# A change to a kernel

A Trainium2 kernel in raw Bass. Each change is traced through the code before it is run; then its result is given, and at the end why.

## The inputs

From the reference program:

~~~python
kernel_name = 'mk_adaln_d1_jaxref_r8_b8add2'
~~~

The reference program's inputs, by name, type and shape:

~~~text
L0_attn_x: float32 [8, 512, 128]
L0_attn_W_in: float32 [256, 128]
L0_attn_conv_w: float32 [128, 3]
L0_attn_W_x: float32 [96, 128]
L0_attn_W_dt: float32 [128, 64]
L0_attn_b_dt: float32 [128]
L0_attn_A_log: float32 [128, 16]
L0_attn_D_param: float32 [128]
L0_attn_W_C: float32 [128, 16]
L0_attn_W_out: float32 [128, 128]
L0_ffn_gate_w: float32 [2, 128]
L0_ffn_w1: float32 [2, 128, 512]
L0_ffn_b1: float32 [2, 512]
L0_ffn_w2: float32 [2, 512, 128]
L0_ffn_b2: float32 [2, 128]
L0_ffn_sw1: float32 [128, 512]
L0_ffn_sb1: float32 [512]
L0_ffn_sw2: float32 [512, 128]
L0_ffn_sb2: float32 [128]
L0_c: float32 [8, 128]
L0_wmod: float32 [128, 768]
~~~

## The kernel

This version passes the check below. Parts that the changes do not touch are left out, as marked.

~~~python
from contextlib import ExitStack
import numpy as np
import concourse.bass as bass
from concourse import mybir
FP32 = mybir.dt.float32
FP32R = mybir.dt.float32r
BF16 = mybir.dt.bfloat16
ALU = mybir.AluOpType
ACT = mybir.ActivationFunctionType
AX = mybir.AxisListType.X
BATCH, T, D = 8, 512, 128
STATES, RANK, HIDDEN, EXPERTS = 16, 64, 512, 2
NETS = EXPERTS + 1
CHUNKS = T // 128
HCH = HIDDEN // 128
TILES = NETS * HCH
PER_UNIT = 2
UNITS = STATES // PER_UNIT
ADDS = UNITS - 1
HALF = 32
LN_EPS, DT_EPS, GATE_FLOOR = 1e-5, 1e-5, 0.25
RING = 4
G_RING = 3
COLS = {}
_at = 0
for _name, _n in (("conv", 3), ("b_dt", 1), ("a_log", STATES), ("d", 1), ("b1", TILES), ("b2", NETS),
                  ("c", BATCH), ("gate", EXPERTS)):
    COLS[_name] = (_at, _at + _n)
    _at += _n
N_COLS = _at
SLOT_TILES = [[2], [3, 4], [5], [6, 7], [8], [9, 10], [11], [0, 1]]
assert sorted(sum(SLOT_TILES, [])) == list(range(TILES))
MISC_ORDER = [("mask", -2), ("c", -1), ("o", -1), ("dt", 1), ("x2t", -1), ("b", 1), ("xn2t", -1), ("gate", -1)]
def adaln_kernel(nc, x, xT, cols, wsq, wmod, wlow, w1, w2, sel, ident, outT):
    ctx = ExitStack()
    with ctx:
        def sb(name, shape, dt=FP32):
            return ctx.enter_context(nc.sbuf_tensor(name, shape, dt))
        def sem(name):
            return ctx.enter_context(nc.semaphore(name))
        cols_sb = sb("cols_sb", [128, N_COLS])
        wsq_sb = sb("wsq_sb", [128, 4 * D])
        wmod_sb = sb("wmod_sb", [128, 6 * D])
        wlow_sb = sb("wlow_sb", [RANK, 4 * D])
        w1_sb = sb("w1_sb", [128, NETS, HIDDEN])
        w2_sb = sb("w2_sb", [128, NETS, HCH, D])
        w1_high = sb("w1_high", [128, HIDDEN], FP32R)
        w1_low = sb("w1_low", [128, HIDDEN], FP32R)
        sel_in = sb("sel_in", [128, STATES])
        ident_sb = sb("ident_sb", [128, 128])
        ident_bf = sb("ident_bf", [128, 128], BF16)
        sel_sb = sb("sel_sb", [128, STATES, 128], FP32R)
        m_dt = sb("m_dt", [128, D])
        m_c = sb("m_c", [128, D])
# ... lines 55 to 59 left out
        mod = sb("mod", [128, 6, BATCH])
# ... lines 61 to 65 left out
        def col(name, i=0, n=1):
            return cols_sb[:, COLS[name][0] + i:COLS[name][0] + i + n]
# ... lines 68 to 86 left out
        x2_norm, x2_tok = x_norm[:, 0], x_tok[:, 0]
# ... lines 88 to 97 left out
        b_var = sb("b_var", [128, CHUNKS])
        b_rstd = sb("b_rstd", [128, CHUNKS])
        mean_two = sb("mean_two", [128, CHUNKS])
        neg_mean = sb("neg_mean", [128, CHUNKS])
        b_shift = sb("b_shift", [128, CHUNKS])
        h2 = sb("h2", [128, NETS, T])
        h2_high = sb("h2_high", [128, T], FP32R)
        h2_low = sb("h2_low", [128, T], FP32R)
        g_max = sb("g_max", [128, CHUNKS])
        g_sub = sb("g_sub", [128, CHUNKS, EXPERTS])
        g_exp = sb("g_exp", [128, CHUNKS, EXPERTS])
        g_den = sb("g_den", [128, CHUNKS])
        g_inv = sb("g_inv", [128, CHUNKS])
        g_prob = sb("g_prob", [128, CHUNKS, EXPERTS])
        g_first = sb("g_first", [128, CHUNKS], BF16)
        g_ring = sb("g_ring", [128, G_RING, T])
        net_sb = sb("net_sb", [128, T])
        out_sb = sb("out_sb", [128, T])
        bank = ctx.enter_context(nc.psum_tensor("bank", [128, 8, 512], FP32))
        misc = bank[:, 7, :]
        net_out = bank[:, 6, :]
        ld_cols, ld_wsq, ld_wmod, ld_wlow = sem("ld_cols"), sem("ld_wsq"), sem("ld_wmod"), sem("ld_wlow")
        ld_w1, ld_w2, ld_sel, ld_ident, ld_xT = sem("ld_w1"), sem("ld_w2"), sem("ld_sel"), sem("ld_ident"), sem("ld_xT")
# ... lines 121 to 131 left out
        dt_act, dt_relu, dt_done, u_done = sem("dt_act"), sem("dt_relu"), sem("dt_done"), sem("u_done")
# ... lines 133 to 136 left out
        x2t_mm, b_stats_done, b_mv_done = sem("x2t_mm"), sem("b_stats_done"), sem("b_mv_done")
        x2_tok_done = sem("x2_tok_done")
        b_var_done, b_rstd_done, b_norm_done = sem("b_var_done"), sem("b_rstd_done"), sem("b_norm_done")
        xn2t_mm, h2_done = sem("xn2t_mm"), sem("h2_done")
        gate_mm, gate_dve, gate_exp = sem("gate_mm"), sem("gate_dve"), sem("gate_exp")
        mask_mm, first_done, second_done = sem("mask_mm"), sem("first_done"), sem("second_done")
        net_scaled, h2_low_done = sem("net_scaled"), sem("h2_low_done")
        w1_high_done, w1_low_done = sem("w1_high_done"), sem("w1_low_done")
        hid_mm, hid_done, net_mm = sem("hid_mm"), sem("hid_done"), sem("net_mm")
        out_done, stored = sem("out_done"), sem("stored")
        MISC_FREED = {"b": (b_lo, 1, 1), "gate": (gate_dve, 6, 2), "c": (cs_done, 1, 1), "o": (attn_done, 1, 1),
                      "mask": (first_done, 1, 1), "dt": (dt_act, 3, 1), "x2t": (x2_tok_done, 1, 1),
                      "xn2t": (h2_done, 2, 2)}
        def seq(tile, b):
            return tile[:, bass.ds(b * T, T)]
        def settled(eng):
            eng.wait_ge(consts_set, 4)
        def units_released(i, k):
            k -= RING
            if k < 0:
                i, k = i - 1, k + UNITS
            return ADDS * i + max(k, 1)
        def stages(i):
            if not isinstance(i, int):
                return dict.fromkeys(("prepare", "scan", "mix", "experts"), True)
            return {n: 0 <= i + o < BATCH for n, o in
                    (("prepare", 1), ("scan", 0), ("mix", -1), ("experts", -2))}
        FIRST_LOOPED, END_LOOPED = 3, BATCH - 1
        GROUPS = [(0, 1), (1, 2), (2, 4), (4, 6), (6, 8)]
        assert GROUPS[-1][1] == BATCH
        def run_steps(eng, step):
            for i in range(FIRST_LOOPED):
                step(i, i % 2)
            with eng.Fori(0, (END_LOOPED - FIRST_LOOPED) // 2) as q:
                for half in range(2):
                    step(FIRST_LOOPED + half + 2 * q, (FIRST_LOOPED + half) % 2)
            for i in range(END_LOOPED, BATCH + 2):
                step(i, i % 2)
        block = ctx.enter_context(nc.Block())
        @block.sync
        def _(sp):
            x_v = x.rearrange("b (c p) d -> p b c d", p=128)
            for (first, end), loaded in zip(GROUPS, ld_x):
                sp.dma_start(x_tok[:, first:end], x_v[:, first:end]).then_inc(loaded, 16)
                if first == 0:
                    sp.dma_start(ident_sb[:], ident).then_inc(ld_ident, 16)
                    sp.dma_start(wsq_sb[:], wsq).then_inc(ld_wsq, 16)
            sp.dma_start(wlow_sb[:], wlow).then_inc(ld_wlow, 16)
            sp.dma_start(x_res[:], xT).then_inc(ld_xT, 16)
            sp.dma_start(w1_sb[:], w1).then_inc(ld_w1, 16)
            sp.dma_start(w2_sb[:], w2).then_inc(ld_w2, 16)
            with sp.Fori(0, BATCH) as b:
                sp.wait_ge(out_done, b + 1)
                sp.dma_start(outT[:, bass.ds(b * T, T)], out_sb[:]).then_inc(stored, 16)
            sp.wait_ge(stored, 16 * BATCH)
        @block.tensor
        def _(pe):
# ... lines 194 to 199 left out
            def transposes(b, par, normalised, count):
                pe.wait_ge(normalised, count)
                if not isinstance(b, int) or b >= 2:
                    pe.wait_ge(a_h_done, b - 1)
                for c in range(CHUNKS):
                    last = nc.tensor.transpose(bank[:, 4 + par, c * 128:(c + 1) * 128], x_norm[:, par, c], ident_sb[:])
                last.then_inc(a_xt_done, 1)
            def project(b, par):
                pe.wait_ge(a_h_done, b + 1)
                if not isinstance(b, int) or b >= 2:
                    pe.wait_ge(conv_done, 2 * b - 2)
                nc.tensor.matmul(bank[:, 6 + par], w_xc, h1[:, par], start=True, stop=True).then_inc(xc_mm, 1)
                if not isinstance(b, int) or b >= 2:
                    pe.wait_ge(zs_done, b - 1)
                nc.tensor.matmul(bank[:, par], w_z, h1[:, par], start=True, stop=True).then_inc(z_mm, 1)
            pe.wait_ge(ld_ident, 16)
            transposes(0, 0, a_norm_done, CHUNKS)
            pe.wait_ge(ld_wlow, 16)
            nc.tensor.matmul(bank[:, 3, 0:D], wlow_sb[:, 0:D], wlow_sb[:, D:2 * D], start=True, stop=True)
            nc.tensor.matmul(bank[:, 3, D:2 * D], wlow_sb[:, 2 * D:3 * D], wlow_sb[:, 3 * D:4 * D],
                             start=True, stop=True).then_inc(low_mm, 1)
            pe.wait_ge(ld_wsq, 16)
            transposes(1, 1, a_norm_done, 2 * CHUNKS)
            project(0, 0)
            def pair(q):
                b = 2 * q + 1
                transposes(b + 1, 0, a_norm_done, CHUNKS * (q + 3))
                project(b, 1)
                transposes(b + 2, 1, a_norm_pool, 2 * (q + 1))
                project(b + 1, 0)
# ... lines 230 to 233 left out
            pe.wait_ge(xs_done, 1)
            nc.tensor.matmul(bank[:, 2], w_b, seq(xs_all, 0), start=True, stop=True).then_inc(b_mm, 1)
            nc.tensor.matmul(bank[:, 3], m_dt[:], seq(xs_all, 0), start=True, stop=True).then_inc(dt_mm, 1)
            pair(BATCH // 2 - 2)
            project(BATCH - 1, 1)
            pe.wait_ge(zs_done, BATCH)
            pe.wait_ge(dt_relu, 1)
            pe.wait_ge(dt_act, 1)
            pe.wait_ge(sel_done, 1)
            pe.wait_ge(ident_done, 1)
            pe.wait_ge(w1_low_done, 1)
            pe.wait_ge(ld_w1, 16)
            pe.wait_ge(ld_w2, 16)
            def misc_free(user, i):
                names = [n for n, _ in MISC_ORDER]
                at = names.index(user)
                if isinstance(i, int):
                    for n, (name, o) in enumerate(MISC_ORDER):
                        done = min(max(i + o + (n < at), 0), BATCH)
                        if done and name != user:
                            s, per, read = MISC_FREED[name]
                            pe.wait_ge(s, per * (done - 1) + read)
                else:
                    name, o = MISC_ORDER[at - 1]
                    s, per, read = MISC_FREED[name]
                    pe.wait_ge(s, per * (i + o - (at == 0)) + read)
            def step(i, par):
                on = stages(i)
                p, j, f = i + 1, i - 1, i - 2
                def hidden(b, t):
                    if t == 0:
                        pe.wait_ge(h2_low_done, b + 1)
                    if t == HCH:
                        pe.wait_ge(first_done, b + 1)
                    if t == 2 * HCH:
                        pe.wait_ge(second_done, b + 1)
                    n = TILES * b + t - 1
                    if not isinstance(b, int) or n > 0:
                        pe.wait_ge(hid_done, n)
                    e, m = divmod(t, HCH)
                    rows = slice(m * 128, (m + 1) * 128)
                    out = bank[:, 4 + t % 2]
                    if e == 0:
                        nc.tensor.matmul(out, w1_high[:, rows], h2_high[:], start=True, stop=False)
                        nc.tensor.matmul(out, w1_low[:, rows], h2_high[:], start=False, stop=False)
                        nc.tensor.matmul(out, w1_high[:, rows], h2_low[:], start=False, stop=True).then_inc(hid_mm, 1)
                    else:
                        nc.tensor.matmul(out, w1_sb[:, e, rows], h2[:, e], start=True, stop=True).then_inc(hid_mm, 1)
                def output(b, t):
                    e, m = divmod(t, HCH)
                    if t == 0 and (not isinstance(b, int) or b > 0):
                        pe.wait_ge(net_scaled, b)
                    pe.wait_ge(hid_done, TILES * b + t + 1)
                    nc.tensor.matmul(net_out, w2_sb[:, e, m], g_ring[:, t % G_RING],
                                     start=(t == 0), stop=(t == TILES - 1)).then_inc(net_mm, 1)
                def experts_tiles(b, k):
                    for t in SLOT_TILES[k]:
                        hidden(b, t)
                        if t:
                            output(b, t - 1)
                    if t == TILES - 1:
                        output(b, t)
                for k in range(UNITS):
                    if on["scan"]:
# ... lines 298 to 300 left out
                        if not isinstance(i, int) or n > 0:
                            pe.wait_ge(scan_done, n)
                        for s in range(PER_UNIT):
                            last = nc.tensor.matmul(bank[:, PER_UNIT * (k % 2) + s], sel_sb[:, PER_UNIT * k + s],
                                                    b_two[:, par], start=True, stop=True)
                        last.then_inc(b_cast, 1)
                    if k == 0 and on["experts"]:
                        misc_free("mask", i)
                        pe.wait_ge(gate_dve, 6 * f + 6)
                        for c in range(CHUNKS):
                            last = nc.tensor.matmul(misc[:, c * 128:(c + 1) * 128],
                                                    g_first[:, c:c + 1].to_broadcast([128, 128]), ident_bf[:],
                                                    start=True, stop=True)
                        last.then_inc(mask_mm, 1)
                    if k == 1 and on["mix"]:
                        misc_free("c", i)
                        nc.tensor.matmul(misc, m_c[:], seq(xs_all, j), start=True, stop=True).then_inc(c_mm, 1)
                    if k == 2 and on["mix"]:
                        misc_free("o", i)
                        pe.wait_ge(y_done, j + 1)
                        nc.tensor.matmul(misc, w_out, y_sb, start=True, stop=True).then_inc(o_mm, 1)
                    if k == 3 and on["prepare"]:
                        if isinstance(i, int) and i == 0:
                            pe.wait_ge(conv_done, 2 * BATCH)
                            pe.wait_ge(xs_done, BATCH)
                        misc_free("dt", i)
                        nc.tensor.matmul(misc, m_dt[:], seq(xs_all, p), start=True, stop=True).then_inc(dt_mm, 1)
                    if k == 4 and on["mix"]:
                        misc_free("x2t", i)
                        pe.wait_ge(x2_done, j + 1)
                        for c in range(CHUNKS):
                            last = nc.tensor.transpose(misc[:, c * 128:(c + 1) * 128], x2_two[:, 1 - par, c], ident_sb[:])
                        last.then_inc(x2t_mm, 1)
                    if k == 5 and on["prepare"]:
                        misc_free("b", i)
                        nc.tensor.matmul(misc, w_b, seq(xs_all, p), start=True, stop=True).then_inc(b_mm, 1)
                    if k == 6 and on["mix"]:
                        misc_free("xn2t", i)
                        pe.wait_ge(b_norm_done, CHUNKS * j + CHUNKS)
                        for c in range(CHUNKS):
                            last = nc.tensor.transpose(misc[:, c * 128:(c + 1) * 128], x2_norm[:, c], ident_sb[:])
                        last.then_inc(xn2t_mm, 1)
                    if k == 7 and on["mix"]:
                        misc_free("gate", i)
                        pe.wait_ge(h2_done, 2 * j + 2)
                        for c in range(CHUNKS):
                            last = nc.tensor.matmul(misc[:, EXPERTS * c:EXPERTS * (c + 1)], h2[:, 0, c * 128:(c + 1) * 128],
                                                    col("gate", 0, EXPERTS), start=True, stop=True)
                        last.then_inc(gate_mm, 1)
                    if k < UNITS - 1 and on["experts"]:
                        experts_tiles(f, k)
                    if k == UNITS - 1 and on["mix"]:
                        experts_tiles(j, k)
            run_steps(pe, step)
        @block.scalar
        def _(act):
            act.dma_start(cols_sb[:], cols).then_inc(ld_cols, 16)
            act.dma_start(wmod_sb[:], wmod).then_inc(ld_wmod, 16)
            act.dma_start(sel_in[:], sel).then_inc(ld_sel, 16)
            act.wait_ge(ld_cols, 16)
            nc.scalar.activation(c_silu[:], col("c", 0, BATCH), ACT.Silu).then_inc(cond_done, 1)
            act.wait_ge(ld_sel, 16)
            nc.scalar.activation(sel_sb[:], sel_in[:].unsqueeze(2).to_broadcast([128, STATES, 128]), ACT.Copy).then_inc(sel_done, 1)
            def modulate(b, par):
                act.wait_ge(a_xt_done, b + 1)
                if not isinstance(b, int) or b >= 2:
                    act.wait_ge(z_mm, b - 1)
                settled(act)
                nc.scalar.activation(h1[:, par], bank[:, 4 + par], ACT.Identity, bias=mod[:, 0, bass.ds(b, 1)],
                                     scale=mod[:, 1, bass.ds(b, 1)]).then_inc(a_h_done, 1)
            def middle_tap_and_z(b, par):
                act.wait_ge(xc_mm, b + 1)
                if not isinstance(b, int) or b >= 2:
                    act.wait_ge(xs_done, b - 1)
                nc.scalar.activation(conv[:, par], bank[:, 6 + par], ACT.Copy, scale=col("conv", 1)).then_inc(conv_mid, 1)
                act.wait_ge(z_mm, b + 1)
                settled(act)
                nc.scalar.activation(seq(zs_all, b), bank[:, par], ACT.Silu).then_inc(zs_done, 1)
            def silu_conv(b, par):
                act.wait_ge(conv_done, 2 * b + 2)
                settled(act)
                nc.scalar.activation(seq(xs_all, b), conv[:, par], ACT.Silu).then_inc(xs_done, 1)
            def split_b(p, par, projected):
                act.wait_ge(b_mm, p + 1)
                nc.scalar.activation(b_two[:, par], projected, ACT.Copy).then_inc(b_hi, 1)
            def dt_parts(p, projected):
                act.wait_ge(dt_mm, p + 1)
                if not isinstance(p, int) or p > 0:
                    act.wait_ge(dt_done, p)
                nc.scalar.activation(dt_pos[:], projected, ACT.Relu, bias=col("b_dt")).then_inc(dt_relu, 1)
                nc.scalar.activation(dt_abs[:], projected, ACT.Abs, bias=col("b_dt")).then_inc(dt_act, 1)
            def dt_logarithm(p):
                act.wait_ge(dt_act, 3 * p + 1)
                nc.scalar.activation(dt_abs[:], dt_abs[:], ACT.Exp, scale=-1.0).then_inc(dt_act, 1)
                act.wait_ge(dt_act, 3 * p + 2)
                nc.scalar.activation(dt_log[:], dt_abs[:], ACT.Ln, bias=ones_col[:]).then_inc(dt_act, 1)
            def decays(i, k, par):
                if k == 0:
                    act.wait_ge(dt_done, i + 1)
                n = UNITS * i + k - RING + 1
                if not isinstance(i, int) or n > 0:
                    act.wait_ge(scan_done, n)
                for s in range(PER_UNIT):
                    n = PER_UNIT * k + s
                    last = nc.scalar.activation(a_ring[:, k % RING, s, 1:T], dt_two[:, par, 1:T], ACT.Exp,
                                                scale=a_neg[:, n:n + 1])
                last.then_inc(decay_done, 1)
            act.wait_ge(mod_done, 1)
            modulate(0, 0)
            modulate(1, 1)
            middle_tap_and_z(0, 0)
            def pair(q):
                b = 2 * q + 1
                modulate(b + 1, 0)
                middle_tap_and_z(b, 1)
                silu_conv(b - 1, 0)
                modulate(b + 2, 1)
                middle_tap_and_z(b + 1, 0)
                silu_conv(b, 1)
            with act.Fori(0, BATCH // 2 - 2) as q:
                pair(q)
            split_b(0, 0, bank[:, 2])
            pair(BATCH // 2 - 2)
            middle_tap_and_z(BATCH - 1, 1)
            silu_conv(BATCH - 2, 0)
            dt_parts(0, bank[:, 3])
            silu_conv(BATCH - 1, 1)
            act.wait_ge(ld_w1, 16)
            nc.scalar.activation(w1_high[:], w1_sb[:, 0], ACT.Copy).then_inc(w1_high_done, 1)
            nc.scalar.preload_act_table_set("natural_log_exp_and_others")
            dt_logarithm(0)
            nc.scalar.activation(a_pos[:], col("a_log", 0, STATES), ACT.Exp).then_inc(a_exp_done, 1)
            act.wait_ge(a_exp_done, 1)
            nc.scalar.activation(a_neg[:], a_pos[:], ACT.Copy, scale=-1.0).then_inc(a_done, 1)
            act.wait_ge(a_done, 1)
            act.wait_ge(consts_set, 4)
            decays(0, 0, 0)
            def step(i, par):
                on = stages(i)
                p, j, f = i + 1, i - 1, i - 2
                for k in range(UNITS):
                    if k == 7 and on["experts"]:
                        act.wait_ge(net_mm, TILES * f + TILES)
                        if not isinstance(f, int) or f > 0:
                            act.wait_ge(out_done, f)
                        settled(act)
                        nc.scalar.activation(net_sb[:], net_out, ACT.Identity, bias=b2_gb[:, bass.ds(f, 1)],
                                             scale=mod[:, 5, bass.ds(f, 1)]).then_inc(net_scaled, 1)
                    if k == 3 and on["prepare"]:
                        dt_parts(p, misc)
                    if k == 4 and on["mix"]:
                        act.wait_ge(x2t_mm, j + 1)
                        if not isinstance(j, int) or j > 0:
                            act.wait_ge(b_norm_done, CHUNKS * j)
                        nc.scalar.activation(x2_tok.rearrange("p c d -> p (c d)"), misc, ACT.Copy).then_inc(x2_tok_done, 1)
                    if k == 5 and on["prepare"]:
                        split_b(p, 1 - par, misc)
                    if k == 6 and on["mix"]:
                        act.wait_ge(xn2t_mm, j + 1)
                        if not isinstance(j, int) or j > 0:
                            act.wait_ge(h2_low_done, j)
                            act.wait_ge(second_done, j)
                            act.wait_ge(hid_mm, TILES * j - TILES + HCH)
                        settled(act)
                        for h in (h2_high[:], h2[:, 0]):
                            nc.scalar.activation(h, misc, ACT.Identity, bias=mod[:, 3, bass.ds(j, 1)],
                                                 scale=mod[:, 4, bass.ds(j, 1)]).then_inc(h2_done, 1)
                    if k == 7 and on["mix"]:
                        act.wait_ge(gate_dve, 6 * j + 2)
                        nc.scalar.activation(g_exp[:], g_sub[:], ACT.Exp).then_inc(gate_exp, 1)
                    if on["experts" if k < UNITS - 1 else "mix"]:
                        b = f if k < UNITS - 1 else j
                        for t in SLOT_TILES[k]:
                            act.wait_ge(hid_mm, TILES * b + t + 1)
                            n = TILES * b + t - G_RING + 1
                            if not isinstance(b, int) or n > 0:
                                act.wait_ge(net_mm, n)
                            nc.scalar.activation(g_ring[:, t % G_RING], bank[:, 4 + t % 2], ACT.Relu,
                                                 bias=col("b1", t)).then_inc(hid_done, 1)
                    if k == 5 and on["mix"]:
                        act.wait_ge(b_rstd_done, 2 * j + 2)
                        for c in range(CHUNKS):
                            nc.scalar.activation(x2_norm[:, c], x2_tok[:, c], ACT.Identity, bias=b_shift[:, c:c + 1],
                                                 scale=b_rstd[:, c:c + 1]).then_inc(b_norm_done, 1)
                    if k == 4 and on["prepare"]:
                        dt_logarithm(p)
                    if k < UNITS - 1 and on["scan"]:
                        decays(i, k + 1, par)
                    if k == UNITS - 1 and on["prepare"]:
                        decays(p, 0, 1 - par)
            run_steps(act, step)
        @block.vector
        def _(dve):
# ... lines 494 to 497 left out
            def statistics(n):
                first, end = GROUPS[n]
                dve.wait_ge(ld_x[n], 16)
                for b in range(first, end):
                    for c in range(CHUNKS):
                        last = nc.vector.bn_stats(a_stats[:, CHUNKS * b + c], x_tok[:, b, c])
                last.then_inc(a_stats_done, 1)
                g = slice(CHUNKS * first, CHUNKS * end)
                even, odd = a_stats[:, g, 0:3], a_stats[:, g, 3:6]
# ... lines 507 to 517 left out
            def normalise(b, par):
                if not isinstance(b, int) or b >= 2:
                    dve.wait_ge(a_xt_done, b - 1)
                for c in range(CHUNKS):
                    stat = bass.ds(b * CHUNKS + c, 1)
                    nc.vector.tensor_scalar(x_norm[:, par, c], x_tok[:, bass.ds(b, 1), c], a_mean[:, stat],
                                            a_rstd[:, stat], ALU.subtract, ALU.mult).then_inc(a_norm_done, 1)
            def convolve(b, par):
                xc = bank[:, 6 + par]
                dve.wait_ge(conv_mid, b + 1)
                nc.vector.scalar_tensor_tensor(conv[:, par, 1:T], xc[:, 0:T - 1], col("conv", 0), conv[:, par, 1:T],
                                               ALU.mult, ALU.add).then_inc(conv_done, 1)
                dve.wait_ge(conv_done, 2 * b + 1)
                nc.vector.scalar_tensor_tensor(conv[:, par, 0:T - 1], xc[:, 1:T], col("conv", 2), conv[:, par, 0:T - 1],
                                               ALU.mult, ALU.add).then_inc(conv_done, 1)
            def b_low(p, par, projected):
                dve.wait_ge(b_hi, p + 1)
                low = b_two[HALF:2 * HALF, par]
                nc.vector.tensor_tensor(low, projected[HALF:2 * HALF], low, ALU.subtract).then_inc(b_lo, 1)
            def dt_sum(p, par):
                dve.wait_ge(dt_relu, p + 1)
                dve.wait_ge(dt_act, 3 * p + 3)
                nc.vector.scalar_tensor_tensor(dt_two[:, par], dt_log[:], DT_EPS, dt_pos[:],
                                               ALU.add, ALU.add).then_inc(dt_done, 1)
# ... lines 542 to 564 left out
            dve.wait_ge(low_mm, 1)
            nc.vector.tensor_copy(m_dt[:], bank[:, 3, 0:D]).then_inc(low_done, 1)
            nc.vector.tensor_copy(m_c[:], bank[:, 3, D:2 * D]).then_inc(low_done, 1)
            dve.wait_ge(ld_ident, 16)
            nc.vector.tensor_copy(ident_bf[:], ident_sb[:]).then_inc(ident_done, 1)
            for b in range(0, BATCH, 2):
                group = b // 2 + 2
# ... lines 572 to 580 left out
            dve.wait_ge(dt_done, 1)
            nc.vector.tensor_tensor(u_two[:, 0], dt_two[:, 0], seq(xs_all, 0), ALU.mult).then_inc(u_done, 1)
            def step(i, par):
                on = stages(i)
                p, j, f = i + 1, i - 1, i - 2
                for k in range(UNITS):
                    pair = bank[:, PER_UNIT * (k % 2):PER_UNIT * (k % 2) + PER_UNIT]
                    if on["scan"]:
                        if k == 0:
                            dve.wait_ge(u_done, i + 1)
                        dve.wait_ge(b_cast, UNITS * i + k + 1)
                        u_rep = u_two[:, par].unsqueeze(1).to_broadcast([128, PER_UNIT, T])
                        nc.vector.tensor_tensor(pair, pair, u_rep, ALU.mult).then_inc(bu_done, 1)
                    if k == 0 and on["experts"]:
                        dve.wait_ge(mask_mm, f + 1)
                        nc.vector.tensor_tensor(h2[:, 1], misc, h2[:, 0], ALU.mult).then_inc(first_done, 1)
                    if k == 1 and on["mix"]:
                        dve.wait_ge(c_mm, j + 1)
                        dve.wait_ge(sum_done, j + 1)
                        nc.vector.tensor_tensor(y_sb, misc, s_sum[:], ALU.mult).then_inc(cs_done, 1)
                        dve.wait_ge(cs_done, j + 1)
                        nc.vector.scalar_tensor_tensor(y_sb, seq(xs_all, j), col("d"), y_sb,
                                                       ALU.mult, ALU.add).then_inc(y_done, 1)
                    if k == 2 and on["mix"]:
                        dve.wait_ge(o_mm, j + 1)
                        nc.vector.scalar_tensor_tensor(attn, misc, mod[:, 2, bass.ds(j, 1)], seq(zs_all, j),
                                                       ALU.mult, ALU.mult).then_inc(attn_done, 1)
                    if k == 5 and on["prepare"]:
                        b_low(p, 1 - par, misc)
                    if k == 4 and on["mix"]:
                        dve.wait_ge(x2_tok_done, j + 1)
                        for c in range(CHUNKS):
                            nc.vector.bn_stats(b_stats[:, c], x2_tok[:, c]).then_inc(b_stats_done, 1)
                        dve.wait_ge(b_stats_done, CHUNKS * j + CHUNKS)
                        nc.vector.tensor_tensor(mean_two[:], b_stats[:, :, 1], b_stats[:, :, 4], ALU.add).then_inc(b_mv_done, 1)
# ... lines 616 to 619 left out
                    if k == 7 and on["mix"]:
                        scores = misc[:, 0:EXPERTS * CHUNKS].rearrange("p (c e) -> p c e", e=EXPERTS)
                        dve.wait_ge(gate_mm, j + 1)
                        nc.vector.tensor_reduce(g_max[:], scores, AX, ALU.max).then_inc(gate_dve, 1)
                        dve.wait_ge(gate_dve, 6 * j + 1)
                        nc.vector.tensor_tensor(g_sub[:], scores, g_max[:].unsqueeze(2).to_broadcast([128, CHUNKS, EXPERTS]),
                                                ALU.subtract).then_inc(gate_dve, 1)
                    if on["scan"]:
                        dve.wait_ge(bu_done, UNITS * i + k + 1)
                        dve.wait_ge(decay_done, UNITS * i + k + 1)
                        n = units_released(i, k)
                        if not isinstance(i, int) or UNITS * i + k >= RING:
                            dve.wait_ge(units_added, n)
                        nc.vector.tensor_tensor_scan(
                            s_ring[:, k % RING].rearrange("p s t -> p (s t)"),
                            a_ring[:, k % RING].rearrange("p s t -> p (s t)"),
                            pair.rearrange("p s t -> p (s t)"), 0.0, ALU.mult, ALU.add).then_inc(scan_done, 1)
                    if k == 7 and on["mix"]:
                        dve.wait_ge(gate_exp, j + 1)
                        nc.vector.tensor_reduce(g_den[:], g_exp[:], AX, ALU.add).then_inc(gate_dve, 1)
                        dve.wait_ge(gate_dve, 6 * j + 3)
                        nc.vector.reciprocal(g_inv[:], g_den[:]).then_inc(gate_dve, 1)
                        dve.wait_ge(gate_dve, 6 * j + 4)
                        nc.vector.tensor_tensor(g_prob[:], g_exp[:], g_inv[:].unsqueeze(2).to_broadcast([128, CHUNKS, EXPERTS]),
                                                ALU.mult).then_inc(gate_dve, 1)
                        dve.wait_ge(gate_dve, 6 * j + 5)
                        nc.vector.tensor_tensor(g_first[:], g_prob[:, :, 0], g_prob[:, :, 1], ALU.is_ge).then_inc(gate_dve, 1)
            run_steps(dve, step)
        @block.gpsimd
        def _(pool):
            pool.wait_ge(consts_set, 4)
            def rstd(n):
                first, end = GROUPS[n]
                g = slice(CHUNKS * first, CHUNKS * end)
                pool.wait_ge(a_sum_done, 3 * n + 3)
                nc.gpsimd.tensor_tensor(a_rstd[:, g], a_var[:, g], half_neg[:, g], ALU.pow).then_inc(a_rstd_done, 1)
            def normalise(n):
                b = 2 * n + 3
                tokens = bass.ds(CHUNKS * b, CHUNKS)
                pool.wait_ge(a_xt_done, 2 * n + 2)
                nc.gpsimd.tensor_tensor(x_norm[:, 1], x_tok[:].rearrange("p b c d -> p (b c) d")[:, tokens],
                                        a_mean[:, tokens].unsqueeze(2).to_broadcast([128, CHUNKS, D]),
                                        ALU.subtract).then_inc(a_norm_pool, 1)
                pool.wait_ge(a_norm_pool, 2 * n + 1)
                nc.gpsimd.tensor_tensor(x_norm[:, 1], x_norm[:, 1],
                                        a_rstd[:, tokens].unsqueeze(2).to_broadcast([128, CHUNKS, D]),
                                        ALU.mult).then_inc(a_norm_pool, 1)
            rstd(0)
            rstd(1)
            for group in range(2, len(GROUPS)):
                rstd(group)
                pool.wait_ge(a_rstd_done, group + 1)
                normalise(group - 2)
            def make_u(p, par):
                pool.wait_ge(dt_done, p + 1)
                nc.gpsimd.tensor_tensor(u_two[:, par], dt_two[:, par], seq(xs_all, p), ALU.mult).then_inc(u_done, 1)
            pool.wait_ge(ld_xT, 16)
            pool.wait_ge(w1_high_done, 1)
            nc.gpsimd.tensor_tensor(w1_low[:], w1_sb[:, 0], w1_high[:], ALU.subtract).then_inc(w1_low_done, 1)
            def step(i, par):
                on = stages(i)
                p, j, f = i + 1, i - 1, i - 2
                for k in range(UNITS):
                    if k == 4 and on["mix"]:
                        pool.wait_ge(b_mv_done, (CHUNKS + 1) * (j + 1))
                        if not isinstance(j, int) or j > 0:
                            pool.wait_ge(b_norm_done, CHUNKS * j)
                        nc.gpsimd.tensor_tensor(b_var[:], b_mv[:, :, 1], eps_row[:], ALU.add)
                        nc.gpsimd.tensor_tensor(neg_mean[:], mean_two[:], half_neg[:, 0:CHUNKS], ALU.mult).then_inc(b_var_done, 1)
                        pool.wait_ge(b_var_done, j + 1)
                        nc.gpsimd.tensor_tensor(b_rstd[:], b_var[:], half_neg[:, 0:CHUNKS], ALU.pow).then_inc(b_rstd_done, 1)
                        pool.wait_ge(b_rstd_done, 2 * j + 1)
                        nc.gpsimd.tensor_tensor(b_shift[:], neg_mean[:], b_rstd[:], ALU.mult).then_inc(b_rstd_done, 1)
                    if k == 2 and on["mix"]:
                        pool.wait_ge(attn_done, j + 1)
                        if not isinstance(j, int) or j > 1:
                            pool.wait_ge(out_done, j - 1)
                        nc.gpsimd.tensor_tensor(x2_two[:, 1 - par].rearrange("p c t -> p (c t)"), attn, seq(x_res, j),
                                                ALU.add).then_inc(x2_done, 1)
                    if on["scan"] and k:
                        pool.wait_ge(scan_done, UNITS * i + k + 1)
                        n = ADDS * i + k - 1
                        if not isinstance(i, int) or n > 0:
                            pool.wait_ge(units_added, n)
                        if k == 1 and (not isinstance(i, int) or i > 0):
                            pool.wait_ge(sum_done, i)
                        into = s_ring[:, 0] if k == 1 else s_acc[:]
                        nc.gpsimd.tensor_tensor(s_acc[:], into, s_ring[:, k % RING], ALU.add).then_inc(units_added, 1)
                    if k == 0 and on["experts"]:
                        pool.wait_ge(first_done, f + 1)
                        nc.gpsimd.tensor_tensor(h2[:, 2], h2[:, 0], h2[:, 1], ALU.subtract).then_inc(second_done, 1)
                    if k == 5 and on["prepare"]:
                        make_u(p, 1 - par)
                    if k == 6 and on["mix"]:
                        pool.wait_ge(h2_done, 2 * j + 2)
                        if not isinstance(j, int) or j > 0:
                            pool.wait_ge(hid_mm, TILES * j - TILES + HCH)
                        nc.gpsimd.tensor_tensor(h2_low[:], h2[:, 0], h2_high[:], ALU.subtract).then_inc(h2_low_done, 1)
                if on["scan"]:
                    pool.wait_ge(units_added, ADDS * i + ADDS)
                    if not isinstance(i, int) or i > 0:
                        pool.wait_ge(cs_done, i)
                    nc.gpsimd.tensor_tensor(s_sum[:], s_acc[:, 0], s_acc[:, 1], ALU.add).then_inc(sum_done, 1)
                if on["experts"]:
                    pool.wait_ge(net_scaled, f + 1)
                    if not isinstance(f, int) or f > 0:
                        pool.wait_ge(stored, 16 * f)
                    nc.gpsimd.tensor_tensor(out_sb[:], net_sb[:], x2_two[:, par].rearrange("p c t -> p (c t)"),
                                            ALU.add).then_inc(out_done, 1)
            run_steps(pool, step)
def kernel(**inputs):
# ... lines 731 to 733 left out
    def put(a):
        return np.ascontiguousarray(a)
# ... lines 736 to 766 left out
    aps = [nc.dram_tensor(k, v.shape, mybir.dt.from_np(v.dtype), kind="ExternalInput").ap() for k, v in arrays.items()]
    outT = nc.dram_tensor("outT", (D, BATCH * T), FP32, kind="ExternalOutput").ap()
# ... lines 769 to 772 left out
~~~

## The check

Each version is built for the chip and then run in the instruction-level simulator with its race detector on. The run must end, and the outputs must be finite and agree with the reference within bounds. A version can fail by a data race, a semaphore race, a deadlock, NaN or inf, wrong values, a read of memory that it has not written, or a refusal by the build. The simulator fills memory that was never written with NaN and refuses most reads of bytes that still belong to an earlier tile.

## Change 1, to the kernel above

~~~diff
--- before.py
+++ after.py
@@ -29,8 +29,9 @@
     _at += _n
 N_COLS = _at
 SLOT_TILES = [[2], [3, 4], [5], [6, 7], [8], [9, 10], [11], [0, 1]]
-assert sorted(sum(SLOT_TILES, [])) == list(range(TILES))
-MISC_ORDER = [("mask", -2), ("c", -1), ("o", -1), ("dt", 1), ("x2t", -1), ("b", 1), ("xn2t", -1), ("gate", -1)]
+MASK_AFTER = SLOT_TILES[0][-1]
+assert MASK_AFTER < HCH - 1 and sorted(sum(SLOT_TILES, [])) == list(range(TILES))
+MISC_ORDER = [("c", -1), ("o", -1), ("dt", 1), ("x2t", -1), ("b", 1), ("xn2t", -1), ("gate", -1)]
 def adaln_kernel(nc, x, xT, cols, wsq, wmod, wlow, w1, w2, sel, ident, outT):
     ctx = ExitStack()
     with ctx:
@@ -44,8 +45,6 @@
         wlow_sb = sb("wlow_sb", [RANK, 4 * D])
         w1_sb = sb("w1_sb", [128, NETS, HIDDEN])
         w2_sb = sb("w2_sb", [128, NETS, HCH, D])
-        w1_high = sb("w1_high", [128, HIDDEN], FP32R)
-        w1_low = sb("w1_low", [128, HIDDEN], FP32R)
         sel_in = sb("sel_in", [128, STATES])
         ident_sb = sb("ident_sb", [128, 128])
         ident_bf = sb("ident_bf", [128, 128], BF16)
@@ -101,8 +100,6 @@
         neg_mean = sb("neg_mean", [128, CHUNKS])
         b_shift = sb("b_shift", [128, CHUNKS])
         h2 = sb("h2", [128, NETS, T])
-        h2_high = sb("h2_high", [128, T], FP32R)
-        h2_low = sb("h2_low", [128, T], FP32R)
         g_max = sb("g_max", [128, CHUNKS])
         g_sub = sb("g_sub", [128, CHUNKS, EXPERTS])
         g_exp = sb("g_exp", [128, CHUNKS, EXPERTS])
@@ -140,17 +137,20 @@
         xn2t_mm, h2_done = sem("xn2t_mm"), sem("h2_done")
         gate_mm, gate_dve, gate_exp = sem("gate_mm"), sem("gate_dve"), sem("gate_exp")
         mask_mm, first_done, second_done = sem("mask_mm"), sem("first_done"), sem("second_done")
-        net_scaled, h2_low_done = sem("net_scaled"), sem("h2_low_done")
-        w1_high_done, w1_low_done = sem("w1_high_done"), sem("w1_low_done")
+        net_scaled = sem("net_scaled")
         hid_mm, hid_done, net_mm = sem("hid_mm"), sem("hid_done"), sem("net_mm")
         out_done, stored = sem("out_done"), sem("stored")
         MISC_FREED = {"b": (b_lo, 1, 1), "gate": (gate_dve, 6, 2), "c": (cs_done, 1, 1), "o": (attn_done, 1, 1),
-                      "mask": (first_done, 1, 1), "dt": (dt_act, 3, 1), "x2t": (x2_tok_done, 1, 1),
-                      "xn2t": (h2_done, 2, 2)}
+                      "dt": (dt_act, 3, 1), "x2t": (x2_tok_done, 1, 1),
+                      "xn2t": (h2_done, 1, 1)}
         def seq(tile, b):
             return tile[:, bass.ds(b * T, T)]
         def settled(eng):
             eng.wait_ge(consts_set, 4)
+        def hidden_bank(parity, t):
+            return bank[:, 4 + (parity + t + (t > MASK_AFTER)) % 2]
+        def mask_bank(parity):
+            return bank[:, 4 + (parity + MASK_AFTER + 1) % 2]
         def units_released(i, k):
             k -= RING
             if k < 0:
@@ -241,7 +241,6 @@
             pe.wait_ge(dt_act, 1)
             pe.wait_ge(sel_done, 1)
             pe.wait_ge(ident_done, 1)
-            pe.wait_ge(w1_low_done, 1)
             pe.wait_ge(ld_w1, 16)
             pe.wait_ge(ld_w2, 16)
             def misc_free(user, i):
@@ -260,25 +259,19 @@
             def step(i, par):
                 on = stages(i)
                 p, j, f = i + 1, i - 1, i - 2
-                def hidden(b, t):
+                def hidden(b, parity, t):
                     if t == 0:
-                        pe.wait_ge(h2_low_done, b + 1)
-                    if t == HCH:
+                        pe.wait_ge(h2_done, b + 1)
+                    if t == min(HCH, MASK_AFTER + 2):
                         pe.wait_ge(first_done, b + 1)
                     if t == 2 * HCH:
                         pe.wait_ge(second_done, b + 1)
-                    n = TILES * b + t - 1
+                    n = TILES * b + t - (t != MASK_AFTER + 1)
                     if not isinstance(b, int) or n > 0:
                         pe.wait_ge(hid_done, n)
                     e, m = divmod(t, HCH)
-                    rows = slice(m * 128, (m + 1) * 128)
-                    out = bank[:, 4 + t % 2]
-                    if e == 0:
-                        nc.tensor.matmul(out, w1_high[:, rows], h2_high[:], start=True, stop=False)
-                        nc.tensor.matmul(out, w1_low[:, rows], h2_high[:], start=False, stop=False)
-                        nc.tensor.matmul(out, w1_high[:, rows], h2_low[:], start=False, stop=True).then_inc(hid_mm, 1)
-                    else:
-                        nc.tensor.matmul(out, w1_sb[:, e, rows], h2[:, e], start=True, stop=True).then_inc(hid_mm, 1)
+                    nc.tensor.matmul(hidden_bank(parity, t), w1_sb[:, e, m * 128:(m + 1) * 128], h2[:, e],
+                                     start=True, stop=True).then_inc(hid_mm, 1)
                 def output(b, t):
                     e, m = divmod(t, HCH)
                     if t == 0 and (not isinstance(b, int) or b > 0):
@@ -286,9 +279,9 @@
                     pe.wait_ge(hid_done, TILES * b + t + 1)
                     nc.tensor.matmul(net_out, w2_sb[:, e, m], g_ring[:, t % G_RING],
                                      start=(t == 0), stop=(t == TILES - 1)).then_inc(net_mm, 1)
-                def experts_tiles(b, k):
+                def experts_tiles(b, parity, k):
                     for t in SLOT_TILES[k]:
-                        hidden(b, t)
+                        hidden(b, parity, t)
                         if t:
                             output(b, t - 1)
                     if t == TILES - 1:
@@ -304,14 +297,6 @@
                             last = nc.tensor.matmul(bank[:, PER_UNIT * (k % 2) + s], sel_sb[:, PER_UNIT * k + s],
                                                     b_two[:, par], start=True, stop=True)
                         last.then_inc(b_cast, 1)
-                    if k == 0 and on["experts"]:
-                        misc_free("mask", i)
-                        pe.wait_ge(gate_dve, 6 * f + 6)
-                        for c in range(CHUNKS):
-                            last = nc.tensor.matmul(misc[:, c * 128:(c + 1) * 128],
-                                                    g_first[:, c:c + 1].to_broadcast([128, 128]), ident_bf[:],
-                                                    start=True, stop=True)
-                        last.then_inc(mask_mm, 1)
                     if k == 1 and on["mix"]:
                         misc_free("c", i)
                         nc.tensor.matmul(misc, m_c[:], seq(xs_all, j), start=True, stop=True).then_inc(c_mm, 1)
@@ -342,15 +327,23 @@
                         last.then_inc(xn2t_mm, 1)
                     if k == 7 and on["mix"]:
                         misc_free("gate", i)
-                        pe.wait_ge(h2_done, 2 * j + 2)
                         for c in range(CHUNKS):
                             last = nc.tensor.matmul(misc[:, EXPERTS * c:EXPERTS * (c + 1)], h2[:, 0, c * 128:(c + 1) * 128],
                                                     col("gate", 0, EXPERTS), start=True, stop=True)
                         last.then_inc(gate_mm, 1)
                     if k < UNITS - 1 and on["experts"]:
-                        experts_tiles(f, k)
+                        experts_tiles(f, par, k)
+                    if k == 0 and on["experts"]:
+                        pe.wait_ge(hid_done, TILES * f + MASK_AFTER)
+                        pe.wait_ge(gate_dve, 6 * f + 6)
+                        mask = mask_bank(par)
+                        for c in range(CHUNKS):
+                            last = nc.tensor.matmul(mask[:, c * 128:(c + 1) * 128],
+                                                    g_first[:, c:c + 1].to_broadcast([128, 128]), ident_bf[:],
+                                                    start=True, stop=True)
+                        last.then_inc(mask_mm, 1)
                     if k == UNITS - 1 and on["mix"]:
-                        experts_tiles(j, k)
+                        experts_tiles(j, 1 - par, k)
             run_steps(pe, step)
         @block.scalar
         def _(act):
@@ -425,8 +418,6 @@
             silu_conv(BATCH - 2, 0)
             dt_parts(0, bank[:, 3])
             silu_conv(BATCH - 1, 1)
-            act.wait_ge(ld_w1, 16)
-            nc.scalar.activation(w1_high[:], w1_sb[:, 0], ACT.Copy).then_inc(w1_high_done, 1)
             nc.scalar.preload_act_table_set("natural_log_exp_and_others")
             dt_logarithm(0)
             nc.scalar.activation(a_pos[:], col("a_log", 0, STATES), ACT.Exp).then_inc(a_exp_done, 1)
@@ -455,33 +446,31 @@
                         nc.scalar.activation(x2_tok.rearrange("p c d -> p (c d)"), misc, ACT.Copy).then_inc(x2_tok_done, 1)
                     if k == 5 and on["prepare"]:
                         split_b(p, 1 - par, misc)
+                    if k == 5 and on["mix"]:
+                        act.wait_ge(b_rstd_done, 2 * j + 2)
+                        for c in range(CHUNKS):
+                            nc.scalar.activation(x2_norm[:, c], x2_tok[:, c], ACT.Identity, bias=b_shift[:, c:c + 1],
+                                                 scale=b_rstd[:, c:c + 1]).then_inc(b_norm_done, 1)
                     if k == 6 and on["mix"]:
                         act.wait_ge(xn2t_mm, j + 1)
                         if not isinstance(j, int) or j > 0:
-                            act.wait_ge(h2_low_done, j)
                             act.wait_ge(second_done, j)
                             act.wait_ge(hid_mm, TILES * j - TILES + HCH)
                         settled(act)
-                        for h in (h2_high[:], h2[:, 0]):
-                            nc.scalar.activation(h, misc, ACT.Identity, bias=mod[:, 3, bass.ds(j, 1)],
-                                                 scale=mod[:, 4, bass.ds(j, 1)]).then_inc(h2_done, 1)
+                        nc.scalar.activation(h2[:, 0], misc, ACT.Identity, bias=mod[:, 3, bass.ds(j, 1)],
+                                             scale=mod[:, 4, bass.ds(j, 1)]).then_inc(h2_done, 1)
                     if k == 7 and on["mix"]:
                         act.wait_ge(gate_dve, 6 * j + 2)
                         nc.scalar.activation(g_exp[:], g_sub[:], ACT.Exp).then_inc(gate_exp, 1)
                     if on["experts" if k < UNITS - 1 else "mix"]:
-                        b = f if k < UNITS - 1 else j
+                        b, parity = (f, par) if k < UNITS - 1 else (j, 1 - par)
                         for t in SLOT_TILES[k]:
                             act.wait_ge(hid_mm, TILES * b + t + 1)
                             n = TILES * b + t - G_RING + 1
                             if not isinstance(b, int) or n > 0:
                                 act.wait_ge(net_mm, n)
-                            nc.scalar.activation(g_ring[:, t % G_RING], bank[:, 4 + t % 2], ACT.Relu,
+                            nc.scalar.activation(g_ring[:, t % G_RING], hidden_bank(parity, t), ACT.Relu,
                                                  bias=col("b1", t)).then_inc(hid_done, 1)
-                    if k == 5 and on["mix"]:
-                        act.wait_ge(b_rstd_done, 2 * j + 2)
-                        for c in range(CHUNKS):
-                            nc.scalar.activation(x2_norm[:, c], x2_tok[:, c], ACT.Identity, bias=b_shift[:, c:c + 1],
-                                                 scale=b_rstd[:, c:c + 1]).then_inc(b_norm_done, 1)
                     if k == 4 and on["prepare"]:
                         dt_logarithm(p)
                     if k < UNITS - 1 and on["scan"]:
@@ -591,9 +580,6 @@
                         dve.wait_ge(b_cast, UNITS * i + k + 1)
                         u_rep = u_two[:, par].unsqueeze(1).to_broadcast([128, PER_UNIT, T])
                         nc.vector.tensor_tensor(pair, pair, u_rep, ALU.mult).then_inc(bu_done, 1)
-                    if k == 0 and on["experts"]:
-                        dve.wait_ge(mask_mm, f + 1)
-                        nc.vector.tensor_tensor(h2[:, 1], misc, h2[:, 0], ALU.mult).then_inc(first_done, 1)
                     if k == 1 and on["mix"]:
                         dve.wait_ge(c_mm, j + 1)
                         dve.wait_ge(sum_done, j + 1)
@@ -634,6 +620,10 @@
                             s_ring[:, k % RING].rearrange("p s t -> p (s t)"),
                             a_ring[:, k % RING].rearrange("p s t -> p (s t)"),
                             pair.rearrange("p s t -> p (s t)"), 0.0, ALU.mult, ALU.add).then_inc(scan_done, 1)
+                    if k == 0 and on["experts"]:
+                        dve.wait_ge(mask_mm, f + 1)
+                        nc.vector.tensor_tensor(h2[:, 1], mask_bank(par), h2[:, 0],
+                                                ALU.mult).then_inc(first_done, 1)
                     if k == 7 and on["mix"]:
                         dve.wait_ge(gate_exp, j + 1)
                         nc.vector.tensor_reduce(g_den[:], g_exp[:], AX, ALU.add).then_inc(gate_dve, 1)
@@ -674,8 +664,6 @@
                 pool.wait_ge(dt_done, p + 1)
                 nc.gpsimd.tensor_tensor(u_two[:, par], dt_two[:, par], seq(xs_all, p), ALU.mult).then_inc(u_done, 1)
             pool.wait_ge(ld_xT, 16)
-            pool.wait_ge(w1_high_done, 1)
-            nc.gpsimd.tensor_tensor(w1_low[:], w1_sb[:, 0], w1_high[:], ALU.subtract).then_inc(w1_low_done, 1)
             def step(i, par):
                 on = stages(i)
                 p, j, f = i + 1, i - 1, i - 2
@@ -710,11 +698,6 @@
                         nc.gpsimd.tensor_tensor(h2[:, 2], h2[:, 0], h2[:, 1], ALU.subtract).then_inc(second_done, 1)
                     if k == 5 and on["prepare"]:
                         make_u(p, 1 - par)
-                    if k == 6 and on["mix"]:
-                        pool.wait_ge(h2_done, 2 * j + 2)
-                        if not isinstance(j, int) or j > 0:
-                            pool.wait_ge(hid_mm, TILES * j - TILES + HCH)
-                        nc.gpsimd.tensor_tensor(h2_low[:], h2[:, 0], h2_high[:], ALU.subtract).then_inc(h2_low_done, 1)
                 if on["scan"]:
                     pool.wait_ge(units_added, ADDS * i + ADDS)
                     if not isinstance(i, int) or i > 0:
~~~

### Trace

1. The hunks in order:
 - Constants: `MASK_AFTER = SLOT_TILES[0][-1]` = 2, and the assert 2 < 3 holds; "mask" leaves `MISC_ORDER`.
 - SBUF: `w1_high`, `w1_low`, `h2_high`, `h2_low` go, with `h2_low_done`, `w1_high_done`, `w1_low_done`.
 - `MISC_FREED["xn2t"]` becomes `(h2_done, 1, 1)`; `hidden_bank` and `mask_bank` appear (banks 4 and 5).
 - PE: `hidden` becomes one FP32 matmul with new waits; the mask matmuls move from bank 7 to bank 4/5, after tile 2; the gate loses its `h2_done` wait.
 - ACT: normalisation of x2 moves ahead of the slot 5 tiles; one `h2` activation instead of two.
 - DVE: the `first_done` multiply moves after scan 0 and reads `mask_bank(par)`.
 - Pool: the `h2_low` and `w1_low` work goes.

2. Bank sequence. With parity P, tiles 0,1,2 use 4+(P+t)%2 and tiles 3..11 use 4+(P+t+1)%2. For P=0: t0→4, t1→5, t2→4, mask→4+(0+3)%2=5, t3→4, t4→5, ..., t11→4. For P=1: t0→5, t1→4, t2→5, mask→4, t3→5, t11→5. Each batch has 13 uses, so parity must flip per batch. Batch f in step i=f+2 uses `par` = i%2 = f%2; batch j=i-1 at k=7 uses 1-par = j%2. They agree. In the loop, the first value is 3+half+2q and par=(3+half)%2, consistent.

3. Do the hidden waits cover bank reuse? `n = TILES*b + t - (t != 3)`, a wait for hid_done ≥ n.
 - t=0 of b: wait 12b-1, so tile 10 of b-1 was read. For b=1, P=1, t0→5. Batch 0's tile 10 is at 4+(0+10+1)%2=5, tile 11 at 4. Tile 10 is the prior user of bank 5: closed.
 - t=1→4 in b=1: wait 12b, tile 11 read: closed. t=2→5: wait 12b+1, tile 0 read: closed.
 - mask→4: wait `TILES*f + MASK_AFTER` = 12f+2, tiles 0 and 1 read; tile 1 was in bank 4: closed.
 - t=3→5: wait 12b+3, tile 2 read, which was in bank 5: closed.
 - t=4→4: the previous user is the mask, read by DVE. `t == min(4, 4)` = 4 waits `first_done` ≥ b+1: closed. Its hid_done wait is 12b+3.
 - t=5→5: wait 12b+4, tile 3 read: closed.

4. Does another user of banks 4/5 remain? In the prologue, `transposes` writes bank 4+par and `modulate` reads it. The last transposes are b=7; project(7,1) waits a_h_done ≥ 8, so every modulate read is done before the first hidden matmul. Banks 6/7: the misc use waits conv_done 2*BATCH at i==0, k==3, unchanged; that prologue guard precedes the first misc use, since c, o and the mask were inactive at i=0.

5. `misc_free` with the mask gone. Names are c,o,dt,x2t,b,xn2t,gate. For the symbolic user "c", at=0, so MISC_ORDER[-1] = gate with o=-1: the count is 6*(i-1-1)+2. Gate of batch i-2 ran at step i-1, so DVE's second gate_dve of that batch is 6(i-2)+2: closed, both reads of `misc` by DVE precede it. For "xn2t", predecessor b (1): b_lo ≥ (i+1)+1; b_low is the only increment and follows ACT's split through b_hi: closed. For "gate", predecessor xn2t, o=-1: h2_done ≥ 1*(i-1)+1 = j+1. That also supplies the h2 read-after-write guard the removed line gave.
 For integer i the loop covers all names: at i=1, user gate: xn2t has o=-1, n=5<at=6 so done=min(max(1-1+1,0),8)=1, h2_done ≥ 1. At i=8 the gate has j=7: done = 8, h2_done ≥ 8. Closed. For user "c" at i=9, mix is off, so no misc use there; the mask no longer uses it.

6. Is `h2[:,0]` overwritten early? ACT writes h2 for j at k=6 of step j+1, when batch j-1's experts are running in the same step. Readers of batch j-1's h2[:,0]: hidden tiles 0..3, gate matmuls, DVE first, Pool second. Waits: second_done ≥ j (Pool read done, which itself waited first_done), hid_mm ≥ 12j-12+4 (tiles 0..3 of j-1). Gate matmul of j-1 precedes on PE and PE completes in order, hence hid_mm covers it. `h2_low` is gone with its reader. Closed.
 h2[:,1] write by DVE for f: previous readers are hidden tiles 4..7 of f-1 and Pool. DVE waits mask_mm f+1, issued after tile 2 of f; PE matmuls complete in program order, and all of f-1's tiles come earlier: closed. h2[:,2] by Pool waits first_done f+1, which follows mask_mm: closed as well.

7. DVE's first multiply reads h2[:,0] of batch f. Its ordering on ACT's write: mask_mm follows hidden(f,0), which waited h2_done. It formerly stood the same way through gate_dve. Operand legality: one PSUM input, one SBUF, fp32 out to SBUF.

8. Slot 0 deadlock test. PE at k=0: b_cast, then hidden(f,2), output(f,1), mask, then k=1. hidden(f,2) waits hid_done 12f+1; tiles 0 and 1 were issued at k=7 of the previous step and ACT reads them there. output(f,1) waits hid_done 12f+2: ACT tiles at k=7. The mask waits gate_dve 6f+6: DVE k=7 of the prior step, after gate_exp by ACT. ACT k=7 order: net_sb, g_exp, tiles 0,1. g_exp waits gate_dve 6j+2, DVE before scan 7. Closed.
 DVE at k=0: mult, scan 0, then waits mask_mm. Scan 0 needs decay_done from ACT, issued before (k=7 of the prior step). PE reaches k=1 b_cast without needing first. DVE waits mask_mm, PE needs hid_done 12f+2, and ACT's tile 1 activation needs net_mm ≥ 12f+1-2 = 12f-1: earlier. No cycle.
 PE k=1: tiles 3,4; tile 4 waits first_done, DVE k=0: closed. hidden(3) waits 12f+3: ACT tile 2 in its k=0, net_mm ≥ 12f: output of the previous batch's tile 11, issued at k=6. Closed.
 At output(b,0), issued at k=7 by hidden 1, `net_scaled ≥ b`: ACT at k=7 starts with net_sb for f=j-1, waits net_mm 12f+12, issued at PE k=6. It waits out_done f, from the previous step's Pool. Closed.

9. ACT slot 5 reorder: x2_norm now waits b_rstd_done 2j+2 before tile 9, 10 relus. Who needs those? SLOT_TILES[5]=[9,10]; PE k=5 after b does hidden(9): hid_done 12f+9, tile 8 from ACT k=4: closed; hidden(10) waits tile 9, so PE waits on ACT. Does b_rstd depend on PE? Pool k=4 waits b_mv_done, DVE k=4 stats, after x2_tok from ACT k=4 and PE's x2t at k=4, earlier than PE k=5. Pool gets to k=4 after scan_done of k=3 and second. DVE k=4: the tail of the stats is left out (lines 616 to 619). DVE k=4 scan: decay of k=4 from ACT at k=3; units_added from Pool. Pool's rstd at k=4 precedes its own add there. No path leads back to ACT k=5. Closed.
 x2_norm overwriting: the previous reader is xn2t of j-1; unchanged, as ACT's h2 write of j-1 waited xn2t_mm. Pool's overwriting waits b_norm_done 4j: unaffected.

10. Removed prologue waits. `w1_low_done` and ACT's `ld_w1`: PE keeps `ld_w1` and `ld_w2`. Gate weights col come from ld_cols; PE's own seeing of ld_cols is transitive through ACT. Pool's `w1_high_done` wait ordered Pool after ACT, but the following Pool reads have own waits (scan_done etc.). xs_all in make_u at p=1: the wait is dt_done p+1, which follows dt_mm, after xs_done on PE: closed. ACT's `mod` uses keep `settled`, and its `act.wait_ge(mod_done, 1)` stays.

11. Legality and numerics: `nc.tensor.matmul` with FP32 w1_sb and h2 both FP32, as expert 1 and 2 already used: no mixed dtype. FP32R splitting removed gives equal or better precision. The mask matmul is bf16 by bf16 into PSUM fp32, four column blocks of one bank, each start=True; a first_mm clears bits but not data, nothing accumulates. Bank conflict: while DVE reads bank 4 for the mask (P=1), PE writes tile 3 to bank 5: disjoint. ACT reads tile 2 in bank 5 while the mask is written to 4: disjoint.

12. Last trips: i=9 has only experts, f=7, par=1: mask bank 4, tiles 2..11, tiles 0 and 1 done at i=8 with 1-par=1. Consistent. Semaphore totals: h2_done 8, first_done 8, hid_done 96. Every wait is met by one engine's ordered increments.

13. Weighing: the riskiest new access is PE's tile 4 write into the bank DVE reads as the mask, closed by `if t == min(HCH, MASK_AFTER + 2): pe.wait_ge(first_done, b + 1)`. No fault found on the printed lines; the forecast is a pass.

Verdict before the run: it passes the check (chance of passing: 90 in 100).

### Result

The version passed the check.

## Why change 1 passed

A near version deadlocked:

~~~text
DeadlockException: Deadlock detected!
simulate(): machine quiescent with 14 timeline(s) still parked — deadlock:
  Core 0: DVE waits for PE, PE waits for ACT, ACT waits for DVE.
  The program has branches, so an instruction said to be still to come may never run.
  Core 0: DVE is stuck at I-2297 (TensorReduce, kernel.py:609): gate_mm (Sem167) is 0 and must be >= 1. PE I-303 (Matmult, kernel.py:344) would add 1, but comes 7 instructions after I-293, where PE is stuck; 5 more instructions would add to it.
[cut]
~~~

From that version to this one (the hunks that bear on the fault; 3 others are left out):

~~~diff
--- before.py
+++ after.py
@@ -328,4 +326,12 @@
                             last = nc.tensor.transpose(misc[:, c * 128:(c + 1) * 128], x2_norm[:, c], ident_sb[:])
                         last.then_inc(xn2t_mm, 1)
+                    if k == 7 and on["mix"]:
+                        misc_free("gate", i)
+                        for c in range(CHUNKS):
+                            last = nc.tensor.matmul(misc[:, EXPERTS * c:EXPERTS * (c + 1)], h2[:, 0, c * 128:(c + 1) * 128],
+                                                    col("gate", 0, EXPERTS), start=True, stop=True)
+                        last.then_inc(gate_mm, 1)
+                    if k < UNITS - 1 and on["experts"]:
+                        experts_tiles(f, par, k)
                     if k == 0 and on["experts"]:
                         pe.wait_ge(hid_done, TILES * f + MASK_AFTER)
@@ -339,10 +345,4 @@
                     if k == UNITS - 1 and on["mix"]:
                         experts_tiles(j, 1 - par, k)
-                    if k == 7 and on["mix"]:
-                        misc_free("gate", i)
-                        for c in range(CHUNKS):
-                            last = nc.tensor.matmul(misc[:, EXPERTS * c:EXPERTS * (c + 1)], h2[:, 0, c * 128:(c + 1) * 128],
-                                                    col("gate", 0, EXPERTS), start=True, stop=True)
-                        last.then_inc(gate_mm, 1)
             run_steps(pe, step)
         @block.scalar
~~~

The easiest place to break is slot 7, where three engines meet. ACT runs `g_exp` before the relus of tiles 0 and 1, and `g_exp` first waits `gate_dve` ≥ 6j+2. DVE raises `gate_dve` only after `gate_mm` ≥ j+1. So PE must issue the gate matmuls before anything in slot 7 that needs those relus. `output(b, 0)`, inside `experts_tiles(j, 1 - par, k)`, needs tile 0's: it waits `hid_done` ≥ 12b+1. Here the block with `misc_free("gate", i)` and `last.then_inc(gate_mm, 1)` stands above that call, so the gate does not wait for ACT's relus of tiles 0 and 1 of that batch.

The near version put the gate block after the call. In step i=1 (j=0), hidden tiles 0 and 1 have no `hid_done` wait (n is -1 and 0), so PE likely stops at `output(0, 0)`, needing `hid_done` ≥ 1. ACT likely stops at `gate_dve` ≥ 2. DVE is stuck at I-2297 with `gate_mm` 0, and I-303, which would raise it, comes 7 instructions after PE's stop at I-293. That is the message's ring DVE, PE, ACT, though the message as printed does not name PE's and ACT's waits.

The rule is from the code: each engine here runs its own stream in order, so a wait blocks whatever follows it there.

On a chip. No chip run of this version is shown, and a pass in the simulator leaves that open.

The trace in hindsight. The forecast was right. Step 8 came nearest to deciding it: it gave ACT's order "net_sb, g_exp, tiles 0,1" and the `gate_dve` wait, but closed with "DVE before scan 7" and never said that PE issues the gate matmuls ahead of `output(b, 0)`.

Step 9 is false twice. "hidden(9): hid_done 12f+9, tile 8 from ACT k=4": `n` is 12f+9-1 = 12f+8, so tile 7 must be read, a relu of slot 3. "hidden(10) waits tile 9": `n` is 12f+9, so tile 8. The waits for tiles 8 and 9 stand in `output`, so the step's end is unharmed. Step 12's "Every wait is met by one engine's ordered increments" is too wide: `u_done` is raised by DVE before the steps and by Pool in `make_u`; the three semaphores whose totals it gives are each raised by one engine.

Step 9's `b_mv_done` link rests partly on left-out lines; the result settles that doubt in the simulator.

To carry over. When blocks move within one slot of several engine streams, follow every wait on the consumer (here `g_exp`) back to its producer, and check that the producer is issued before any instruction on its own engine that waits for work the consumer's engine does later.
